# A change to a kernel

A Trainium2 kernel in raw Bass. Each change is traced through the code before it is run; then its result is given, and at the end why.

## The inputs

From the reference program:

~~~python
kernel_name = 'mk_recurrent_d2_jaxref_r8_cf61c7'
~~~

The reference program's inputs, by name, type and shape:

~~~text
L0_attn_x: float32 [1, 1024, 512]
L0_attn_Wqk_w: float32 [128, 512]
L0_attn_Wqk_b: float32 [128]
L0_attn_Wv_w: float32 [64, 512]
L0_attn_Wv_b: float32 [64]
L0_attn_Wo_w: float32 [512, 64]
L0_attn_Wo_b: float32 [512]
L0_ffn_W_base: float32 [512, 512]
L0_ffn_b_base: float32 [512]
L0_ffn_W_router: float32 [8, 512]
L0_ffn_A: float32 [8, 16, 512]
L0_ffn_B: float32 [8, 512, 16]
L1_attn_Wq: float32 [4096, 512]
L1_attn_Wk: float32 [1024, 512]
L1_attn_Wv: float32 [1024, 512]
L1_attn_Wo: float32 [512, 4096]
L1_attn_q_norm_w: float32 [128]
L1_attn_k_norm_w: float32 [128]
L1_ffn_w_up_codes: int32 [704512]
L1_ffn_w_up_absmax: float32 [11008]
L1_ffn_b_up: float32 [1376]
L1_ffn_w_up_lora_a: float32 [512, 16]
L1_ffn_w_up_lora_b: float32 [16, 1376]
L1_ffn_w_down_codes: int32 [704512]
L1_ffn_w_down_absmax: float32 [11008]
L1_ffn_b_down: float32 [512]
L1_ffn_w_down_lora_a: float32 [1376, 16]
L1_ffn_w_down_lora_b: float32 [16, 512]
~~~

## The kernel

This version passes the check below. Parts that the changes do not touch are left out, as marked.

~~~python
import math
import numpy as np
import concourse.bass as bass
from concourse import mybir
from contextlib import ExitStack
F32 = mybir.dt.float32
F32R = mybir.dt.float32r
I32 = mybir.dt.int32
ALU = mybir.AluOpType
ACT = mybir.ActivationFunctionType
AX = mybir.AxisListType
P = 128
TOK, D = 1024, 512
NT, KT = TOK // P, D // P
H0, E0 = 8, 8
NEXP, RANK0 = 8, 16
HKV, GRP, HD = 8, 4, 128
FF, RANK1 = 1376, 16
FT = -(-FF // P)
LN_EPS, RMS_EPS = 1e-5, 1e-6
WQK_H, WQK_L = 0, 2048
WBASE_H, WBASE_L = 4096, 6144
NVAR = 256
WVAR_H, WVAR_L = 8192, 9216
# ... lines 25 to 35 left out
PT = 16384
OT = 19456
ARENA = 21504
FW_HI = (0, 2, 10, 16, 3, 8, 18, 20, 22, 12, 14)
FW_LO = (1, 5, 11, 17, 4, 9, 19, 21, 23, 13, 24)
X2 = 6144
BU, AD, AU, BD = 12288, 13696, 15104, 15616
STACK = 96
C_ID = 0
C_TRI = C_ID + P
C_MASK = C_TRI + NEXP * NEXP
C_BQK = C_MASK + 4
C_QKW = C_BQK + 4
C_BUP = C_QKW + 2
C_SLOPE = C_BUP + FT
C_ISL = C_SLOPE + HKV * GRP
C_EXP = C_ISL + HKV * 5
NCONST = C_EXP + 9
R_BV, R_BO, R_BB = 0, 64, 64 + D
NROWS = 64 + 2 * D
# ... lines 56 to 59 left out
LINES = [(NF4[2 * k + 1] - NF4[2 * k], NF4[2 * k] - 2 * k * (NF4[2 * k + 1] - NF4[2 * k])) for k in range(8)]
DQN = 704
NDQ = FT * 1024 // DQN
# ... lines 63 to 72 stand in the diff
DELTA_AT = {0: (3,), 1: (4,), 2: (5,), 3: (6,), 4: (7,), 5: (8,), 6: (9, 10)}
# ... lines 74 to 81 stand in the diff
           + [("WO", t) for t in range(EARLY, NT)] + [("PQ", 1)]):
    W_AT[_x] = len(W_AT)
FILL_X = 24
BASE_PRE = 6
_b = [("B", 0, m) for m in range(3 * KT)]
FILL = {0: _b[BASE_PRE:10], 1: _b[10:] + [("HN", 0)], 11: [("XB", 0)]}
for _t in range(1, NT):
    _b, _x = [("B", _t, m) for m in range(3 * KT)], 3 * _t - (1 if _t < EARLY else 0)
# ... lines 90 to 134 left out
def slot_items(n):
# ... lines 136 to 202 left out
    put("QK", when=s2)
    ffn(STEPS - 2, ("FH", 0))
    ffn(STEPS - 1, ("FH", 1), "UP")
    put("E", "DB")
# ... lines 207 to 213 stand in the diff
        ("LA", 5), ("LS", 6), ("WO", 7), ("PQ", 0), ("VL", 3), ("SC", 3), ("KT", 2), ("XT", 5), ("LA", 6),
        ("LS", 7), ("KV", 4), ("KT", 3), ("XT", 6), ("VL", 4), ("SQ", 0), ("LA", 7), ("KV", 5), ("SC", 4),
        ("QT", 0), ("XT", 7), ("VL", 5), ("KT", 4), ("KV", 6), ("SC", 5), ("PQ", 1), ("KT", 5), ("KV", 7),
        ("VL", 6), ("SC", 6), ("KT", 6), ("S0", 0), ("VL", 7), ("SC", 7), ("KT", 7), ("SQ", 1), ("QT", 1)]
KV_FREE = {}
for _x in TAIL:
    if _x[0] in ("VL", "SC"):
# ... lines 221 to 224 left out
for _x in TAIL:
    if _x[0] in ("OS", "OH", "XT", "KT", "QT"):
# ... lines 227 to 274 left out
AT, T_LAST, S_END, W_END, PV_END, NCHUNK = _tables()
# ... lines 276 to 295 left out
def hold(eng, sem, value, passed):
    eng.wait_ge(sem, value)
    if not isinstance(value, int):
        eng.sem_inc(passed, 1)
class Tally:
    def __init__(self, eng, sem, passed):
        self.eng, self.sem, self.passed, self.base, self.n = eng, sem, passed, 0, 0
    def done(self, ins):
        ins.then_inc(self.sem, 1)
        self.n += 1
    def settle(self):
        hold(self.eng, self.sem, self.base + self.n, self.passed)
    def link(self, ins):
        self.done(ins)
        self.settle()
# ... lines 311 to 313 left out
def program(nc, x, w0, w1, codes, absmax, lora, consts, rows, rel, out):
    with ExitStack() as ctx:
        def sb(name, shape, dt=F32):
            return ctx.enter_context(nc.sbuf_tensor(name, shape, dt))
        def sem(name):
            return ctx.enter_context(nc.semaphore(name))
# ... lines 320 to 322 left out
        R = sb("R", [P, ARENA], F32R)
        G = sb("G", [P, NT * D])
# ... lines 325 to 328 left out
        REL = sb("REL", [P, TOK])
        RAW = sb("RAW", [P, 2, RAWC])
        QN = sb("QN", [P, 5 * HD])
        VS = sb("VS", [P, 4, HD])
        DQ = sb("DQ", [P, 4, DQN])
        C = sb("C", [P, NCONST])
        JUNK = sb("JUNK", [P, 10, HD], mybir.dt.bfloat16)
        NM = sb("NM", [P, 8])
        SM = sb("SM", [P, 8])
        RI = sb("RI", [P, 8])
        SQ = sb("SQ", [P, 2, 5])
        SQB = sb("SQB", [P, 2, 5])
        SQC = sb("SQC", [P, 2, 5])
# ... lines 342 to 352 stand in the diff
        MS = sb("MS", [P, 5])
        BQ = sb("BQ", [P, 4])
        RS = sb("RS", [P, 2, 8])
        ON = sb("ON", [P, 2, P])
        LA = DQ[:, :, :].rearrange("p a n -> p (a n)")
        HN = LA[:, 0:1024]
        ROWS = LA[:, 1536:1536 + NROWS]
        PBF = PB[:, :]
        CMP = K2F[:, 2048:3072].rearrange("p (a n) -> p a n", a=2)
# ... lines 362 to 367 stand in the diff
        X1 = [REL[:, 0:D], REL[:, D:2 * D], QN[:, 0:D], VS[:, :, :].rearrange("p a n -> p (a n)")] + XS
        X1N = [TMP[2], TMP[3], TMP[2], TMP[3]] + XN
        KN = [QN[:, 4 * HD:5 * HD]] + [K2F[:, 3072 + k * P:3200 + k * P] for k in range(3)]
        SUMS = [CMP[:, 0, :], CMP[:, 1, :], LA[:, 1024:1536], LA[:, 0:512]]
        SHF = K2F[:, 3584:4096]
        CODES = DQ[:, 0, :].bitcast(I32)
        RAWF = RAW[:, :, :].rearrange("p a n -> p (a n)")
        VSF = VS[:, :, :].rearrange("p a n -> p (a n)")
        STAGE = [RAWF[:, 0:1024], REL[:, :], PBF[:, 0:1024], PBF[:, 1024:2048]]
        IDENT = C[:, C_ID:C_ID + P]
        S = [ctx.enter_context(nc.psum_tensor(f"S{k}", [P, 1024], F32)) for k in range(2)]
        T = [ctx.enter_context(nc.psum_tensor(f"T{k}", [P, 512], F32)) for k in range(2)]
        VB = ctx.enter_context(nc.psum_tensor("VB", [P, 512], F32))
# ... lines 381 to 386 stand in the diff
        in_absmax = sem("in_absmax")
        in_lora = sem("in_lora")
        in_fw = [sem(f"in_fw{k}") for k in range(4)]
# ... lines 390 to 393 left out
        t_full = sem("t_full")
        t_act = sem("t_act")
        t_free = sem("t_free")
# ... lines 397 to 407 left out
        masks_ready = sem("masks_ready")
# ... lines 409 to 422 left out
        vf_clear = sem("vf_clear")
        exp_done = sem("exp_done")
        probs_ready = sem("probs_ready")
        w_high = sem("w_high")
        split = sem("split")
# ... lines 428 to 430 left out
        squares = sem("squares")
        inv_ready = sem("inv_ready")
        qk_ready = sem("qk_ready")
# ... lines 434 to 439 stand in the diff
        kv_high = sem("kv_high")
        kv_free = sem("kv_free")
        q0_full = sem("q0_full")
# ... lines 443 to 445 left out
        row_ready = sem("row_ready")
        row_exp = sem("row_exp")
# ... lines 448 to 453 left out
        dq_scaled = sem("dq_scaled")
# ... lines 455 to 469 left out
        p_passed = sem("p_passed")
# ... lines 471 to 480 left out
            if kind != "K":
                return r(base + a, n)
            return r(base + k * 1536, 1536).rearrange("p (k n) -> p k n", k=2)[:, :, 512:768]
# ... lines 484 to 489 stand in the diff
            a = u % 4 if u < 4 else u - 6
            return S[a // 2][:, a % 2 * D:(a % 2 + 1) * D]
        def kv_psum(b, lo, hi):
            k, o = kv_bank(b)
            return S[k][:, o + lo:o + hi]
        def tile(block):
            return R[:, block * 1024:(block + 1) * 1024] if block < 21 else K2[:, (block - 21) * 1024:(block - 20) * 1024]
# ... lines 497 to 502 left out
        def r(off, n, p=P):
            return R[0:p, off:off + n]
        def rf(off, n, p=P):
            return R[0:p, off:off + n].bitcast(F32)
        @block.sync
        def _(sp):
            sp.dma_start(C[:, :], consts).then_inc(in_const, 16)
# ... lines 510 to 529 stand in the diff
            def w1_src(kind, g, group, k):
                rows_ = w1[(2 * g + group) * P:(2 * g + group + 1) * P, :] if isinstance(g, int) \
                    else w1[bass.ds(g * (2 * P) + group * P - 1, P + 1), :][1:P + 1, :] if group \
# ... lines 533 to 537 left out
            def w1_load(kind, group, k, q):
                q = QL1 + q
                sp.wait_ge(split, q - 1)
                sp.dma_start(raw_view(kind, q), w1_src(kind, 0, group, k)).then_inc(in_raw[q % 2], 16)
            def w1_first(kind, group, k):
                w1_load(kind, group, k, C_PRO[kind, group, k])
            def w1_next(kind, g, i, k):
# ... lines 545 to 547 left out
                sp.wait_ge(split, at(g, i, ("CH", kind, k)) + (QL1 - 1))
                sp.dma_start(raw_view(kind, q), w1_src(kind, g, group, k)).then_inc(in_raw[q % 2], 16)
            for t in range(EARLY):
                sp.dma_start(X1[t], x[t * P:(t + 1) * P, :]).then_inc(in_x[t], 16)
            def store_x1(t):
                sp.wait_ge(x1_ready, t + 1)
                sp.dma_start(x1_dram[t * P:(t + 1) * P, :], X1[t]).then_inc(out_x1[t % 4], 16)
# ... lines 555 to 564 left out
            for t in range(EARLY, NT):
                sp.dma_start(X1[t], x[t * P:(t + 1) * P, :]).then_inc(in_x[t % 4], 16)
# ... lines 567 to 592 left out
            def slot(g, i):
# ... lines 594 to 630 left out
                if known == STEPS - 1:
                    sp.wait_ge(s_free, S_END - S_PRO)
                    load_tile(1)
                    sp.wait_ge(t_full, AT[STEPS - 2, "last"] + 1)
                    load_tile(2)
                    load_tile(3)
                if jj == 0 and not (isinstance(g, int) and known == 0):
                    sp.wait_ge(dq_scaled, g * 4 + (i // 4 + 1))
# ... lines 639 to 644 left out
            sp.wait_ge(t_full, AT[STEPS - 1, "last"] + 1)
# ... lines 646 to 650 left out
            sp.wait_ge(dq_scaled, NDQ + 1)
# ... lines 652 to 674 left out
        def _(pool):
            e = nc.gpsimd
# ... lines 677 to 685 stand in the diff
                if bias:
                    ch.link(root)
                    ch.link(e.tensor_tensor(NB[:, k:k + 1], MV[:, k, 0:1], RSTD[:, k:k + 1], ALU.mult))
                    root = e.tensor_scalar(NB[:, k:k + 1], NB[:, k:k + 1], -1.0, 0.0, ALU.mult, ALU.add)
                root.then_inc(rstd_ready, 1)
            def divide(m, a, L, count, scale):
# ... lines 692 to 694 left out
                e.tensor_scalar(pb(m, a, 0, L), pb(m, a, 0, L), RI[:, k:k + 1], scale,
                                ALU.mult, ALU.mult).then_inc(probs_ready, 1)
# ... lines 697 to 703 left out
            def inverse_k(b):
                hold(pool, squares0, b + 1, p_passed)
                ch.link(e.tensor_scalar(SQK[:, 1, b:b + 1], SQK[:, 0, b:b + 1], 1.0 / HD, RMS_EPS, ALU.mult, ALU.add))
                e.tensor_tensor(SQK[:, 2, b:b + 1], SQK[:, 1, b:b + 1], C[:, C_EXP:C_EXP + 1], ALU.pow)\
                    .then_inc(k0_inv, 1)
            hold(pool, in_const, 16, p_passed)
            e.memset(VF[:, :, :, :], 0.0).then_inc(vf_clear, 1)
            hold(pool, vf_clear, 1, p_passed)
            e.memset(VF[:, :, :, E0:E0 + 1], 1.0).then_inc(vf_clear, 1)
# ... lines 713 to 728 stand in the diff
            ch.link(e.tensor_tensor(c1, c1, tri, ALU.mult))
            ch.link(e.tensor_tensor(CMP[:, 0, :], CMP[:, 0, :], CMP[:, 1, :], ALU.add))
            w = CMP[:, 0, :].rearrange("p (n j) -> p n j", j=NEXP)
            h4, h2 = (CMP[:, 1, 0:256].rearrange("p (n j) -> p n j", j=4), CMP[:, 1, 256:384].rearrange("p (n j) -> p n j", j=2))
            ch.link(e.tensor_tensor(h4, w[:, :, 0:4], w[:, :, 4:8], ALU.add))
            ch.link(e.tensor_tensor(h2, h4[:, :, 0:2], h4[:, :, 2:4], ALU.add))
# ... lines 735 to 737 left out
            for t in range(NT):
                hn = HN[:, t * P:(t + 1) * P].rearrange("p (n r) -> p n r", r=RANK0)
                weight = RT[:, 7, t * NEXP:(t + 1) * NEXP].unsqueeze(2).to_broadcast([P, NEXP, RANK0])
                e.tensor_tensor(hn, hn, weight, ALU.mult).then_inc(hn_ready, 1)
            def shift0(u):
# ... lines 743 to 745 left out
                hi = r(PT, 16)
                ch.link(e.tensor_copy(hi, MX[:, :]))
                hi = hi.bitcast(F32).rearrange("p (b h) -> p b h", b=4)
# ... lines 749 to 751 left out
            def add_bias0(t):
                hold(pool, w_free, W_AT["F", t] + 1, p_passed)
                g = G[:, t * D:(t + 1) * D]
                e.tensor_tensor(g, g, ROWS[:, R_BB:R_BB + D], ALU.add).then_inc(y_ready, 1)
            def gate0(t):
# ... lines 757 to 759 left out
                e.tensor_tensor(g, g, TMP[t % 2], ALU.add).then_inc(gate_done, 1)
            def w1_low(kind, group, k):
                q = QL1 + C_PRO[kind, group, k]
                hold(pool, w_high, q + 1, p_passed)
                hold(pool, w_full, W_AT["F", NT - 1] + 1, p_passed)
                e.tensor_tensor(w1_view(kind, k, W_L), raw_view(kind, q), w1_view(kind, k, W_H).bitcast(F32),
# ... lines 766 to 772 stand in the diff
                if x == FILL_X:
                    gate0(NT - 1)
# ... lines 775 to 837 left out
            def add_x1(u):
# ... lines 839 to 842 left out
                e.tensor_tensor(xx, xx, G[:, u * D:(u + 1) * D], ALU.add).then_inc(out_done, 1)
# ... lines 844 to 848 left out
        def _(act):
            e = nc.scalar
            act.wait_ge(in_const, 16)
            def high_xt(k, t):
# ... lines 853 to 865 stand in the diff
                e.activation(TMP[2 + i % 2], bank[:, :], ACT.Identity, bias=BQ[:, blk:blk + 1],
                             scale=MS[:, 2:3] if blk < 2 else MS[:, 4:5]).then_inc(qk_part, 1)
                e.activation(r(PT + i % 2 * 512, 512), bank[:, :], ACT.Identity, bias=C[:, C_BQK + blk:C_BQK + blk + 1])\
                    .then_inc(t_act, 1)
            def qk(i, blk, nt):
# ... lines 871 to 888 stand in the diff
            for i in range(4, 8):
                qk(i, *QK_THEN[i - 3])
            def exp0(x, p):
# ... lines 892 to 894 left out
                e.activation(PT0[x % 2][:, p * 1024:(p + 1) * 1024], S[p][:, :], ACT.Exp).then_inc(st_exp, 1)
            def high_hn(g):
# ... lines 897 to 900 left out
                e.activation(r(OT + g * 1024, 512), (VB, WB)[g][:, :], ACT.Copy).then_inc((xa_high, xb_high)[g], 1)
            def tanh0(t):
# ... lines 903 to 905 left out
                e.activation(TMP[t % 2], G[:, t * D:(t + 1) * D], ACT.Tanh, scale=0.5).then_inc(y_tanh, 1)
            def sums0(u):
# ... lines 908 to 910 left out
                e.activation(SUMS[u], VB[:, :], ACT.Copy).then_inc(sums_ready, 1)
            def w1_high(kind, group, k):
                q = QL1 + C_PRO[kind, group, k]
                act.wait_ge(in_raw[q % 2], 16 * (q // 2 + 1))
                e.activation(w1_view(kind, k, W_H), raw_view(kind, q), ACT.Copy).then_inc(w_high, 1)
            def high_on(t, k, full, high):
# ... lines 917 to 919 left out
                e.activation(r(PT + 1024 + t % 2 * 256, P), T[k % 2][:, 0:P], ACT.Copy).then_inc(high, 1)
            high_hn(0)
            for x in range(NBX):
                for it in unit_items(x):
# ... lines 924 to 927 left out
                    elif it[0] == "HN":
                        t = it[1]
                        act.wait_ge(w_full, W_AT["F", t] + 1)
                        e.activation(G[:, t * D:(t + 1) * D], WB[:, :], ACT.Copy).then_inc(w_free, 1)
# ... lines 932 to 935 left out
                    elif it[0] == "XT":
                        k, t = M_AT[it], it[1]
                        act.wait_ge(m_full, k + 1)
                        e.activation(XT[:, 0, :, t * P:(t + 1) * P], T[k % 2][:, :].rearrange("p (k n) -> p k n", k=KT),
                                     ACT.Copy).then_inc(m_high, 1)
# ... lines 941 to 947 left out
            def sum_squares(m, full, count, bank):
                act.wait_ge(full, count)
# ... lines 950 to 952 left out
            def squares_k(m, tcount, tk):
                act.wait_ge(t_full, tcount)
                e.activation(JUNK[:, m % 2 * 5 + 4, :], tk[:, 0:HD], ACT.Square, accum_out=SQ[:, m % 2, 4:5]).then_inc(squares, 1)
                e.activation(VS[:, (m - 2) % 4, :], tk[:, HD:2 * HD], ACT.Copy).then_inc(t_act, 1)
            def high_q(m, tq, bq):
                act.wait_ge(t_full, tq)
                e.activation(r(QT + m % 2 * 1024, 512), bq[:, :], ACT.Copy, scale=QKW[:, 0:1]).then_inc(t_act, 1)
            def high_k(group, b, tk, bk):
                act.wait_ge(t_full, tk)
                e.activation(kv(group, b * P, P), bk[:, 0:P], ACT.Copy, scale=QKW[:, 1:2]).then_inc(t_act, 1)
            def exp1(m, a, L, count):
                act.wait_ge(s_free, count)
                k = m % 2 * 4 + a
# ... lines 966 to 972 stand in the diff
                    act.wait_ge(pv_done, PV_BASE)
                e.activation(X1N[t], X1[t], ACT.Identity, bias=NB[:, k:k + 1], scale=RSTD[:, k:k + 1]).then_inc(xn_ready, 1)
            for x in TAIL:
                kind, b = x
                if kind == "OS":
                    act.wait_ge(t_act, T_AT[x])
                    act.sem_inc(t_act, 1)
# ... lines 980 to 987 left out
                elif kind == "KV":
# ... lines 989 to 991 left out
                    e.activation(kv(0, 2 * TOK + b * P, P), kv_psum(b, HD, 2 * HD), ACT.Copy).then_inc(kv_high, 1)
# ... lines 993 to 1002 left out
            def lines(g, i, part):
                jj = i % 4
                todo = {(1, 0): (0, 1), (1, 1): (2,), (2, 0): (3, 4), (2, 1): (5,), (3, 0): (6,), (3, 1): (7,)}
                for ln in todo.get((jj, part), ()):
# ... lines 1007 to 1013 left out
                    if ln == 1:
                        act.wait_ge(dq_scaled, chunk + 1)
                    sc, bi = LINES[ln]
                    e.activation(DQ[:, to, :], CODES, ACT.Copy, scale=sc, bias=bi).then_inc(line, 1)
            def slot(g, i):
# ... lines 1019 to 1021 left out
                for it in slot_items(known):
# ... lines 1023 to 1057 left out
                    elif it[0] == "FA":
# ... lines 1059 to 1061 left out
                        e.activation(r(dst, n, STACK), T[AT[known, it] % 2][0:STACK, 0:n], ACT.Copy).then_inc(t_act, 1)
                    elif it == "FB":
                        act.wait_ge(in_lora, 16 * 12)
                        e.activation(r(BU, FT * P, STACK), RAWF[0:STACK, 0:FT * P], ACT.Copy).then_inc(stack_high, 1)
                        e.activation(r(BD, D, STACK), VSF[0:STACK, :], ACT.Copy).then_inc(stack_high, 1)
# ... lines 1067 to 1074 left out
            def high_tile(j):
                act.wait_ge(delta_added, 2 * max(j, FT - 1 if j == FT - 2 else 0) + 2)
                e.activation(tile(FW_HI[j]), STAGE[j % 4], ACT.Copy).then_inc(fw_high, 1)
            def relu(u):
                k, j = up_at(u), u % FT
                act.wait_ge(t_full, k + 1)
                if u >= 2:
                    act.wait_ge(t_free, up_at(u - 2) + 1)
                if u == FT - 1:
                    act.wait_ge(pad_set, 1)
                e.activation(PBF[:, 2048 + u % 2 * 512:2560 + u % 2 * 512], T[k % 2][:, :], ACT.Relu,
                             bias=C[:, C_BUP + j:C_BUP + j + 1]).then_inc(t_act, 1)
            def tanh1(u):
# ... lines 1088 to 1090 left out
                e.activation(DQ[:, u % 4, 0:D], y_psum(u), ACT.Tanh, scale=0.5).then_inc(y_tanh, 1)
            slots(act, slot)
            relu(1)
            act.wait_ge(t_act, T_LAST)
            act.sem_inc(t_act, 1)
# ... lines 1096 to 1105 left out
                tanh1(tt)
        @block.vector
        def _(dve):
# ... lines 1109 to 1119 stand in the diff
                    .then_inc(xn_ready, 1)
            def low_xt(k, t):
                dve.wait_ge(t_act, k + 1)
# ... lines 1123 to 1160 stand in the diff
                dst = (QS if blk < 2 else KS) + blk % 2 * 1024 + nt * 512
                e.scalar_tensor_tensor(r(dst, 512), rf(PT + i % 2 * 512, 512), high, TMP[2 + i % 2], ALU.mult, ALU.add)\
                    .then_inc(t_free, 1)
            def qk(i, blk, nt):
# ... lines 1165 to 1176 stand in the diff
            def by_e(k):
# ... lines 1178 to 1208 stand in the diff
            e.tensor_tensor(CMP[:, 0, :].rearrange("p (t e j) -> p t e j", e=NEXP, j=NEXP), pj, pe_, ALU.is_gt)\
# ... lines 1210 to 1227 stand in the diff
            ch.settle()
            ch.done(e.tensor_tensor(by_e(7), by_e(6), over_e(RT[:, 3, 32:40]), ALU.mult))
            dve.wait_ge(max_done, 16)
            rows_ = SHF.rearrange("p (b h n) -> p b h n", b=4, h=HEADS)
            hi = r(PT + 1024, 16)
            ch.link(e.tensor_copy(hi, MX[:, :]))
            e.tensor_scalar(RT[:, 7, :], RT[:, 7, :], 2.0, None, ALU.mult).then_inc(combine_ready, 1)
            hi = hi.bitcast(F32).rearrange("p (b h) -> p b h", b=4)
# ... lines 1236 to 1249 left out
            def add_shift(u):
# ... lines 1251 to 1253 left out
                e.tensor_tensor(r(q, 512), T[k % 2][:, :], rf(q, 512), ALU.add).then_inc(m_free, 1)
# ... lines 1255 to 1260 left out
            def normalise(t, k, full, free):
# ... lines 1262 to 1267 left out
                elif t >= 6:
                    dve.wait_ge(t_full, T_AT["OH", t - 2] + 1)
                inv = RS[:, t % 2, :].unsqueeze(2).to_broadcast([P, H0, E0])
                e.scalar_tensor_tensor(on[:, :, 0, :], sums[:, :, 0:E0], -1.0 / math.sqrt(H0 * E0), inv,
                                       ALU.mult, ALU.mult).then_inc(on_ready, 1)
# ... lines 1273 to 1353 left out
            def bias_max(m, a, L, scount, bank):
                hold(dve, s_full, scount, v_passed)
                k = m % 2 * 4 + a
                e.tensor_tensor_reduce(out=pb(m, a, 0, L), in0=bank[:, 0:L], in1=REL[:, TOK - L:TOK],
                                       scale=SLC[:, a:a + 1], scalar=3.0e38, op0=ALU.add, op1=ALU.min,
# ... lines 1359 to 1507 left out
            def split_up(u):
                k, o = up_at(u), X2 + u % 2 * 1024
                src = PBF[:, 2048 + u % 2 * 512:2560 + u % 2 * 512]
# ... lines 1511 to 1521 left out
            def result(u):
                dve.wait_ge(y_ready, NT + u + 1)
                g = G[:, u * D:(u + 1) * D]
                e.scalar_tensor_tensor(g, DQ[:, u % 4, 0:D], 0.5, g, ALU.mult, ALU.mult).then_inc(y_scaled, 1)
# ... lines 1526 to 1529 left out
            dve.wait_ge(t_full, T_LAST + 1)
            dve.wait_ge(t_free, T_LAST)
            e.tensor_tensor(G[:, 4 * D:5 * D], G[:, 4 * D:5 * D], T[T_LAST % 2][:, :], ALU.add).then_inc(t_free, 1)
            for u in range(2 * FT):
# ... lines 1534 to 1536 left out
                if u == 0:
                    dve.wait_ge(in_absmax, NDQ * 16)
                    e.tensor_tensor(DQ[:, 1, :], DQ[:, 1, :], DQ[:, 3, :], ALU.mult).then_inc(dq_scaled, 1)
# ... lines 1540 to 1551 left out
        def _(pe):
            e = nc.tensor
            def mm3(dst, lh, ll, rh, rl, start, stop):
                e.matmul(dst, lh, rh, start=start, stop=False)
                e.matmul(dst, lh, rl, start=False, stop=False)
                return e.matmul(dst, ll, rh, start=False, stop=stop)
            def xt(half, kt, a, n):
                return XT[:, half, kt, a:a + n]
            def ring(k):
                if isinstance(k, int) and k < 2:
                    return
                pe.wait_ge(t_free, k - 1)
            def transpose_x(k, t, count):
                ring(k)
                turn_x(k, XN[t % 4], count, t_full)
            def turn_x(k, xn, count, full):
                pe.wait_ge(xn_ready, count)
                for kt in range(KT):
# ... lines 1570 to 1577 stand in the diff
                for kt in range(KT):
                    c = kt * 512 + blk * P
                    last = mm3(T[k % 2][:, :], r(WQK_H + c, P), r(WQK_L + c, P), xt(0, kt, nt * 512, 512),
# ... lines 1581 to 1593 stand in the diff
            def max0(p):
                qb, heads = p // 2, (p % 2 * 2, p % 2 * 2 + 1)
                if p:
                    pe.wait_ge(max_done, 2 * p)
                for c in range(2):
                    for h in heads:
                        b = slice(h * 32, h * 32 + 32)
                        last = e.matmul(S[h % 2][:, c * 512:(c + 1) * 512], R[b, QS + qb * P:QS + (qb + 1) * P],
                                        R[b, KS + c * 512:KS + (c + 1) * 512], start=True, stop=True)
                        if c:
                            last.then_inc(s_full, 1)
            def base_part(t, m):
                if m == 0 and t:
                    pe.wait_ge(w_free, W_AT["F", t])
# ... lines 1608 to 1636 stand in the diff
            def mring(k):
                if k >= 2:
                    pe.wait_ge(m_free, k - 1)
                else:
                    pe.wait_ge(t_free, T_OUT - 1 + k)
# ... lines 1642 to 1648 left out
            def max1(u, j):
# ... lines 1650 to 1652 left out
                if k == 1:
                    pe.wait_ge(t_free, T_OUT)
                for i in range(2):
                    b, blk, tok = rows0(u, heads[i])
# ... lines 1657 to 1659 left out
            def keys0(x, p):
# ... lines 1661 to 1667 left out
                for h in (2 * p, 2 * p + 1):
                    b, blk, tok = rows0(u, h)
# ... lines 1670 to 1859 left out
            def slot(g, i):
# ... lines 1861 to 1863 left out
                for it in slot_items(known):
# ... lines 1865 to 1872 left out
                    elif it[0] == "T":
# ... lines 1874 to 1879 left out
                        bank = T[AT[known, it] % 2]
# ... lines 1881 to 1976 left out
def kernel(**inputs):
# ... lines 1978 to 1983 left out
    qk = a["L0_attn_Wqk_w"].reshape(H0, E0, 2, D)
    bqk = a["L0_attn_Wqk_b"].reshape(H0, E0, 2)
    stacked, bias = [], []
# ... lines 1987 to 1995 left out
    w0 = np.concatenate([tiles(w_qk), tiles(w_var), tiles(a["L0_ffn_W_base"].T), w_exp, w_o], 1)
# ... lines 1997 to 2035 left out
    rows = np.broadcast_to(np.concatenate([a["L0_attn_Wv_b"], a["L0_attn_Wo_b"], a["L0_ffn_b_base"]]), (P, NROWS))
# ... lines 2037 to 2047 left out
~~~

## The check

Each version is built for the chip and then run in the instruction-level simulator with its race detector on. The run must end, and the outputs must be finite and agree with the reference within bounds. A version can fail by a data race, a semaphore race, a deadlock, NaN or inf, wrong values, a read of memory that it has not written, or a refusal by the build. The simulator fills memory that was never written with NaN and refuses most reads of bytes that still belong to an earlier tile.

## Change 1, to the kernel above

~~~diff
--- before.py
+++ after.py
@@ -63,10 +63,10 @@
 RAWC = 768
 def _cut(src, hi, lo, n, step):
     return [(src + a, hi + a, lo + a, min(step, n - a)) for a in range(0, n, step)]
-L0_CHUNKS = (_cut(0, WQK_H, WQK_L, 2048, RAWC) + _cut(2048, WVAR_H, WVAR_L, KT * NVAR, 512)
+L0_CHUNKS = (_cut(2048, WVAR_H, WVAR_L, KT * NVAR, 512) + _cut(0, WQK_H, WQK_L, 2048, RAWC)
              + _cut(3072, WBASE_H, WBASE_L, 2048, RAWC) + _cut(5120, WEXP_H, WEXP_L, 512, 512)
              + _cut(5632, WO0_H, WO0_L, 512, 512))
-W0_QK, W0_VAR, W0_BASE, W0_EXP, W0_O = 3, 5, 8, 9, 10
+W0_VAR, W0_QK, W0_BASE, W0_EXP, W0_O = 2, 5, 8, 9, 10
 NL0 = len(L0_CHUNKS)
 QL1 = NL0
 L_LA, L_LB, L_DLA, L_DLB = 0, 512, 1920, 3328
@@ -74,8 +74,14 @@
 QK_FIRST = ((0, 0), (2, 0), (2, 1))
 QK_THEN = ((1, 0), (3, 0), (3, 1), (0, 1), (1, 1))
 T_A = {}
-for _x in ([("QK",) + x for x in QK_FIRST] + [("VAR", t) for t in range(NT)] + [("QK",) + x for x in QK_THEN]):
-    T_A[_x] = NT + len(T_A)
+for _x in ([("X", t) for t in range(7)] + [("QK", 0, 0), ("X", 7), ("QK", 2, 0), ("QK", 2, 1)] + [("QK",) + x for x in QK_THEN]):
+    T_A[_x] = len(T_A)
+LN_PE = ("X0", "X1", "X2", "V0", "X3", "V1", "X4", "V2", "X5", "V3", "X6", "V4", "Q0", "X7", "Q1", "Q2")
+LN_ACT = ("W0", "A0", "W1", "A1", "X0", "A2", "X1", "W2", "A3", "V0", "X2", "W3", "A4", "V1", "X3", "A5", "V2", "W4", "X4",
+          "A6", "V3", "X5", "A7", "V4", "X6", "Q0", "X7", "Q1", "Q2", "V5", "W5", "V6", "W6", "V7", "W7", "W8", "W9")
+LN_DVE = ("S0", "S1", "N0", "S2", "N1", "S3", "X0", "N2", "X1", "S4", "N3", "V0", "X2", "S5", "N4", "V1", "X3", "S6", "N5", "V2",
+          "X4", "S7", "N6", "V3", "X5", "N7", "V4", "X6", "Q0", "X7", "Q1", "Q2")
+LN_POOL = ("R0", "R1", "W0", "R2", "W1", "R3", "W2", "R4", "W3", "R5", "W4", "R6", "R7", "W5", "W6", "W7", "W8", "W9")
 EARLY = 4
 W_AT = {}
 for _x in ([("F", t) for t in range(EARLY)] + [("XB", 0)] + [("F", t) for t in range(EARLY, NT)] + [("WO", t) for t in range(EARLY)]
@@ -207,7 +213,7 @@
     ffn(STEPS - 2, ("FL", 0))
     ffn(STEPS - 1, ("FL", 1))
     return seq
-T_LN0, T_OUT = 0, 24
+T_OUT = 16
 TAIL = [("KV", 0), ("OS", 4), ("KV", 1), ("VL", 0), ("OH", 4), ("OS", 5), ("KV", 2), ("VL", 1), ("WO", 4),
         ("OH", 5), ("OS", 6), ("KV", 3), ("SC", 0), ("LS", 4), ("WO", 5), ("OH", 6), ("OS", 7), ("VL", 2),
         ("SC", 1), ("KT", 0), ("LA", 4), ("LS", 5), ("WO", 6), ("OH", 7), ("SC", 2), ("KT", 1), ("XT", 4),
@@ -342,11 +348,11 @@
         INV = sb("INV", [P, 2, 5])
         SLC = sb("SLC", [P, 4])
         QKW = sb("QKW", [P, 2])
-        ST = sb("ST", [P, 2, 6])
-        MV = sb("MV", [P, 2, 2])
-        VE = sb("VE", [P, 2])
-        RSTD = sb("RSTD", [P, 2])
-        NB = sb("NB", [P, 2])
+        ST = sb("ST", [P, 8, 6])
+        MV = sb("MV", [P, 8, 2])
+        VE = sb("VE", [P, 8])
+        RSTD = sb("RSTD", [P, 8])
+        NB = sb("NB", [P, 8])
         SQK = sb("SQK", [P, 3, 8])
         MX = sb("MX", [P, 16])
         MH = sb("MH", [P, 2, 2, 16])
@@ -362,6 +368,8 @@
         RT = K2F[:, 3072:3584].rearrange("p (a n) -> p a n", a=8)
         XS = [PBF[:, t * D:(t + 1) * D] for t in range(4)]
         XN = [PBF[:, (4 + t) * D:(5 + t) * D] for t in range(4)]
+        X0 = XS + [G[:, t * D:(t + 1) * D] for t in range(4)]
+        W0_STAGE = [G[:, 2048:2816], G[:, 2816:3584], G[:, 3584:4096]]
         TMP = [PBF[:, (8 + t) * D:(9 + t) * D] for t in range(4)]
         PT0 = [PBF[:, k * HEADS * D:(k + 1) * HEADS * D] for k in range(2)]
         VF = K2F[:, 0:2048].rearrange("p (b h e) -> p b h e", b=NT, h=H0)
@@ -381,6 +389,9 @@
         WB = ctx.enter_context(nc.psum_tensor("WB", [P, 512], F32))
         in_const = sem("in_const")
         in_rows = sem("in_rows")
+        in_bv = sem("in_bv")
+        in_late = [sem(f"in_late{k}") for k in range(4)]
+        in_w0 = [sem(f"in_w0{k}") for k in range(3)]
         in_x = [sem(f"in_x{k}") for k in range(4)]
         in_raw = [sem(f"in_raw{k}") for k in range(2)]
         in_codes = sem("in_codes")
@@ -434,6 +445,10 @@
         var_ready = sem("var_ready")
         rstd_ready = sem("rstd_ready")
         xn_ready = sem("xn_ready")
+        nb_ready = sem("nb_ready")
+        var_full = sem("var_full")
+        var_act = sem("var_act")
+        var_free = sem("var_free")
         ones_set = sem("ones_set")
         bo_high = sem("bo_high")
         kv_full = sem("kv_full")
@@ -484,6 +499,9 @@
         def raw_view(kind, q):
             v = RAW[:, q % 2, 0:512]
             return v.rearrange("p (k n) -> p k n", k=2) if kind == "K" else v
+        def raw0(q):
+            n = L0_CHUNKS[q][3]
+            return W0_STAGE[q - 2][:, 0:n] if 2 <= q < W0_QK else RAW[:, q % 2, 0:n]
         def y_psum(u):
             if u in (4, 5):
                 return (VB, WB)[u - 4][:, :]
@@ -510,20 +528,25 @@
             for t in range(4):
                 sp.dma_start(XS[t], x[t * P:(t + 1) * P, :]).then_inc(in_x[t], 16)
             def raw(q, src, rows_=P):
-                if q >= 2:
-                    sp.wait_ge(split, q - 1)
+                sp.wait_ge(split, 2 if q < 7 else q - 1)
                 n = src.shape[-1]
                 sp.dma_start(RAW[0:rows_, q % 2, 0:n], src).then_inc(in_raw[q % 2], 16)
-            for q in range(2):
+            def first_chunk(q):
                 src, _, _, n = L0_CHUNKS[q]
-                raw(q, w0[:, src:src + n])
-            sp.dma_start(ROWS, rows).then_inc(in_rows, 16)
-            for t in range(4, NT):
-                sp.wait_ge(xn_ready, t - 3)
-                sp.dma_start(XS[t % 4], x[t * P:(t + 1) * P, :]).then_inc(in_x[t % 4], 16)
-                if t >= 5:
-                    src, _, _, n = L0_CHUNKS[t - 3]
-                    raw(t - 3, w0[:, src:src + n])
+                sp.dma_start(raw0(q), w0[:, src:src + n]).then_inc(in_raw[q] if q < 2 else in_w0[q - 2], 16)
+            def late_x(t):
+                sp.dma_start(X0[t], x[t * P:(t + 1) * P, :]).then_inc(in_late[t - 4], 16)
+            first_chunk(0)
+            first_chunk(1)
+            sp.dma_start(ROWS[:, 0:R_BO], rows[:, 0:R_BO]).then_inc(in_bv, 16)
+            late_x(4)
+            late_x(5)
+            first_chunk(2)
+            late_x(6)
+            late_x(7)
+            first_chunk(3)
+            first_chunk(4)
+            sp.dma_start(ROWS[:, R_BO:NROWS], rows[:, R_BO:NROWS]).then_inc(in_rows, 16)
             for q in range(5, NL0):
                 src, _, _, n = L0_CHUNKS[q]
                 raw(q, w0[:, src:src + n])
@@ -677,9 +700,9 @@
             ch = Tally(pool, p_chain, p_passed)
             def low_half(q, hi, lo, n, np_=P):
                 hold(pool, w_high, q + 1, p_passed)
-                e.tensor_tensor(r(lo, n, np_), RAW[0:np_, q % 2, 0:n], rf(hi, n, np_), ALU.subtract).then_inc(split, 1)
+                e.tensor_tensor(r(lo, n, np_), raw0(q), rf(hi, n, np_), ALU.subtract).then_inc(split, 1)
             def rstd(t, bias=False):
-                k = t % 2
+                k = t % NT
                 hold(pool, var_ready, t + 1, p_passed)
                 ch.link(e.tensor_scalar(VE[:, k:k + 1], MV[:, k, 1:2], 1.0, LN_EPS, ALU.mult, ALU.add))
                 root = e.tensor_tensor(RSTD[:, k:k + 1], VE[:, k:k + 1], C[:, C_EXP:C_EXP + 1], ALU.pow)
@@ -713,16 +736,13 @@
             hold(pool, vf_clear, 2, p_passed)
             e.memset(C[FF % P:P, C_BUP + FT - 1:C_BUP + FT], 1.0).then_inc(pad_set, 1)
             hold(pool, pad_set, 1, p_passed)
-            rstd(0)
-            rstd(1)
-            rstd(2)
-            for q in range(W0_VAR):
-                src, hi, lo, n = L0_CHUNKS[q]
-                low_half(q, hi, lo, n)
-                rstd(3 + q)
-            for q in range(W0_VAR, NL0):
-                src, hi, lo, n = L0_CHUNKS[q]
-                low_half(q, hi, lo, n)
+            for what, q in LN_POOL:
+                q = int(q)
+                if what == "R":
+                    rstd(q)
+                else:
+                    _, hi, lo, n = L0_CHUNKS[q]
+                    low_half(q, hi, lo, n)
             tri = C[:, C_TRI:C_TRI + 64].unsqueeze(1).to_broadcast([P, NT, 64])
             c1 = CMP[:, 1, :].rearrange("p (t n) -> p t n", t=NT)
             hold(pool, compared, 2, p_passed)
@@ -766,7 +786,7 @@
                                 ALU.subtract).then_inc(split, 1)
             def add_x(t):
                 hold(pool, w_free, W_AT["WO", t] + 1, p_passed)
-                hold(pool, in_x[t % 4], 16 * (t // 4 + 3), p_passed)
+                hold(pool, in_x[t % 4], 16 * (t // 4 + 2), p_passed)
                 e.tensor_tensor(X1[t], X1[t], G[:, t * D:(t + 1) * D], ALU.add).then_inc(x1_ready, 1)
             pool.wait_ge(in_rows, 16)
             for x in range(NBX):
@@ -853,13 +873,21 @@
                 act.wait_ge(t_full, k + 1)
                 e.activation(XT[:, 0, :, t * P:(t + 1) * P], T[k % 2][:, :].rearrange("p (k n) -> p k n", k=KT),
                              ACT.Copy).then_inc(t_act, 1)
-            def high_half(q, hi, n, np_=P, count=None):
-                act.wait_ge(in_raw[q % 2], 16 * (q // 2 + 1) if count is None else count)
-                e.activation(r(hi, n, np_), RAW[0:np_, q % 2, 0:n], ACT.Copy).then_inc(w_high, 1)
-            for t in range(NT):
-                high_xt(T_LN0 + t, t)
-                if t < W0_VAR:
-                    high_half(t, L0_CHUNKS[t][1], L0_CHUNKS[t][3])
+            def high_half(q, hi, n):
+                if 2 <= q < W0_QK:
+                    act.wait_ge(in_w0[q - 2], 16)
+                    act.sem_inc(in_raw[q % 2], 16)
+                else:
+                    act.wait_ge(in_raw[q % 2], 16 * (q // 2 + 1))
+                e.activation(r(hi, n), raw0(q), ACT.Copy).then_inc(w_high, 1)
+            def apply0(t):
+                act.wait_ge(nb_ready, t + 1)
+                if t >= 4:
+                    act.wait_ge(t_full, T_A["X", t - 4] + 1)
+                e.activation(XN[t % 4], X0[t], ACT.Identity, bias=NB[:, t:t + 1], scale=RSTD[:, t:t + 1]).then_inc(xn_ready, 1)
+            def high_var(t):
+                act.wait_ge(var_full, t + 1)
+                e.activation(HN[:, t * P:(t + 1) * P], (VB, WB)[t % 2][:, 64:192], ACT.Copy).then_inc(var_act, 1)
             def qk_halves(i, blk, bank):
                 if i >= 2:
                     act.wait_ge(t_free, T_A[("QK",) + (QK_FIRST + QK_THEN)[i - 2]] + 1)
@@ -871,18 +899,23 @@
                 k = T_A["QK", blk, nt]
                 act.wait_ge(t_full, k + 1)
                 qk_halves(i, blk, T[k % 2])
-            act.wait_ge(masks_ready, 5)
-            for i in range(3):
-                qk(i, *QK_FIRST[i])
-            for t in range(NT):
-                k = T_A["VAR", t]
-                act.wait_ge(t_full, k + 1)
-                e.activation(HN[:, t * P:(t + 1) * P], T[k % 2][:, 64:192], ACT.Copy).then_inc(t_act, 1)
-                if W0_VAR + t < NL0:
-                    high_half(W0_VAR + t, L0_CHUNKS[W0_VAR + t][1], L0_CHUNKS[W0_VAR + t][3])
+            e.activation(r(PT + 2560, P, 64), IDENT[0:64, :], ACT.Copy, scale=0.0, bias=1.0 / 32).then_inc(ones_set, 1)
+            for what, t in LN_ACT:
+                t = int(t)
+                if what == "W":
+                    high_half(t, L0_CHUNKS[t][1], L0_CHUNKS[t][3])
+                elif what == "A":
+                    apply0(t)
+                elif what == "X":
+                    high_xt(T_A["X", t], t)
+                elif what == "V":
+                    high_var(t)
+                else:
+                    if t == 0:
+                        act.wait_ge(masks_ready, 5)
+                    qk(t, *QK_FIRST[t])
             act.wait_ge(in_rows, 16)
             e.activation(r(PT + 2048, D, 64), ROWS[0:64, R_BO:R_BO + D], ACT.Copy).then_inc(bo_high, 1)
-            e.activation(r(PT + 2560, P, 64), IDENT[0:64, :], ACT.Copy, scale=0.0, bias=1.0 / 32).then_inc(ones_set, 1)
             act.wait_ge(row_ready, 1)
             e.activation(RT[:, 2, :], RT[:, 1, :], ACT.Exp).then_inc(row_exp, 1)
             qk(3, *QK_THEN[0])
@@ -966,7 +999,7 @@
                 e.activation(pb(m, a, 0, L), pb(m, a, 0, L), ACT.Exp, scale=-1.0, bias=NM[:, k:k + 1],
                              accum_out=SM[:, k:k + 1]).then_inc(exp_done, 1)
             def apply_act(t):
-                k = t % 2
+                k = t % NT
                 act.wait_ge(rstd_ready, NT + t + 1)
                 act.wait_ge(x1_ready, t + 1)
                 if t == EARLY:
@@ -1109,11 +1142,11 @@
             e = nc.vector
             ch = Tally(dve, v_chain, v_passed)
             def stats(t, src):
-                k = t % 2
+                k = t % NT
                 ch.link(e.bn_stats(ST[:, k, :], src))
                 e.bn_aggr(MV[:, k, :], ST[:, k, :]).then_inc(var_ready, 1)
             def apply(t, src, slot_):
-                k = t % 2
+                k = t % NT
                 dve.wait_ge(var_ready, t + 1)
                 dve.wait_ge(rstd_ready, t + 1)
                 e.tensor_scalar(slot_, src, MV[:, k, 0:1], RSTD[:, k:k + 1], ALU.subtract, ALU.mult)\
@@ -1123,38 +1156,6 @@
                 e.tensor_tensor(XT[:, 1, :, t * P:(t + 1) * P], T[k % 2][:, :].rearrange("p (k n) -> p k n", k=KT),
                                 XT[:, 0, :, t * P:(t + 1) * P].bitcast(F32), ALU.subtract).then_inc(t_free, 1)
             dve.wait_ge(in_const, 16)
-            ch.done(e.tensor_scalar(QKW[:, 0:1], C[:, C_QKW:C_QKW + 1], 1.0 / math.sqrt(HD), None, ALU.mult))
-            e.memset(CMP[:, 0, 0:8], 0.0).then_inc(dq_scaled, 1)
-            ch.done(e.tensor_copy(QKW[:, 1:2], C[:, C_QKW + 1:C_QKW + 2]))
-            ch.done(e.tensor_scalar(SLC[:, :], C[:, C_SLOPE:C_SLOPE + 4], -1.0, None, ALU.mult))
-            lq, lk = C[:, C_MASK + 1:C_MASK + 2], C[:, C_MASK + 3:C_MASK + 4]
-            ch.link(e.tensor_tensor(MS[:, 0:1], lq, lk, ALU.mult))
-            ch.done(e.tensor_tensor(MS[:, 1:2], C[:, C_MASK:C_MASK + 1], MS[:, 0:1], ALU.add))
-            ch.done(e.tensor_tensor(MS[:, 2:3], lq, MS[:, 0:1], ALU.subtract))
-            ch.done(e.tensor_tensor(MS[:, 3:4], C[:, C_MASK + 2:C_MASK + 3], MS[:, 0:1], ALU.add))
-            e.tensor_tensor(MS[:, 4:5], lk, MS[:, 0:1], ALU.subtract).then_inc(masks_ready, 1)
-            ch.settle()
-            dve.wait_ge(masks_ready, 1)
-            for blk in range(4):
-                b = C[:, C_BQK + blk:C_BQK + blk + 1]
-                if blk < 2:
-                    e.tensor_tensor(BQ[:, blk:blk + 1], b, MS[:, 2:3], ALU.mult).then_inc(masks_ready, 1)
-                else:
-                    e.scalar_tensor_tensor(BQ[:, blk:blk + 1], b, MS[:, 4:5], MS[:, 0:1], ALU.mult, ALU.add)\
-                        .then_inc(masks_ready, 1)
-            ch.done(e.memset(SHF, 0.0))
-            for t in range(NT + 2):
-                if t < NT:
-                    dve.wait_ge(in_x[t % 4], 16 * (t // 4 + 1))
-                    if t >= 2:
-                        dve.wait_ge(xn_ready, t - 1)
-                    stats(t, XS[t % 4])
-                if 1 <= t <= NT:
-                    if t >= 5:
-                        dve.wait_ge(t_full, t - 4)
-                    apply(t - 1, XS[(t - 1) % 4], XN[(t - 1) % 4])
-                if t >= 2:
-                    low_xt(t - 2, t - 2)
             def join_parts(i, blk, nt):
                 dve.wait_ge(qk_part, i + 1)
                 high = MS[:, 1:2] if blk < 2 else MS[:, 3:4]
@@ -1165,12 +1166,12 @@
                 dve.wait_ge(t_act, T_A["QK", blk, nt] + 1)
                 join_parts(i, blk, nt)
             def var(t):
-                k = T_A["VAR", t]
-                dve.wait_ge(t_act, k + 1)
-                ch.done(e.tensor_copy(RT[:, 0, t * 8:t * 8 + 8], T[k % 2][:, 192:200]))
-                e.tensor_tensor(VF[:, t, :, 0:E0], T[k % 2][:, 0:64].rearrange("p (h e) -> p h e", h=H0),
+                bank = (VB, WB)[t % 2]
+                dve.wait_ge(var_act, t + 1)
+                ch.done(e.tensor_copy(RT[:, 0, t * 8:t * 8 + 8], bank[:, 192:200]))
+                e.tensor_tensor(VF[:, t, :, 0:E0], bank[:, 0:64].rearrange("p (h e) -> p h e", h=H0),
                                 ROWS[:, R_BV:R_BV + 64].rearrange("p (h e) -> p h e", h=H0), ALU.add)\
-                    .then_inc(t_free, 1)
+                    .then_inc(var_free, 1)
             def max0(x):
                 dve.wait_ge(s_full, x + 1)
                 e.tensor_reduce(MX[:, x:x + 1], S[x % 2][:, :], AX.X, ALU.max, negate=True).then_inc(max_done, 1)
@@ -1178,31 +1179,72 @@
                 return RT[:, k, :].rearrange("p (t e) -> p t e", e=NEXP)
             def over_e(a):
                 return a.unsqueeze(2).to_broadcast([P, NT, NEXP])
-            qk(0, *QK_FIRST[0])
-            qk(1, *QK_FIRST[1])
-            qk(2, *QK_FIRST[2])
-            dve.wait_ge(in_rows, 16)
-            dve.wait_ge(vf_clear, 2)
-            var(0)
-            var(1)
-            for t in range(2, NT):
-                max0(t - 2)
-                var(t)
+            def set_masks():
+                ch.done(e.tensor_scalar(QKW[:, 0:1], C[:, C_QKW:C_QKW + 1], 1.0 / math.sqrt(HD), None, ALU.mult))
+                e.memset(CMP[:, 0, 0:8], 0.0).then_inc(dq_scaled, 1)
+                ch.done(e.tensor_copy(QKW[:, 1:2], C[:, C_QKW + 1:C_QKW + 2]))
+                ch.done(e.tensor_scalar(SLC[:, :], C[:, C_SLOPE:C_SLOPE + 4], -1.0, None, ALU.mult))
+                lq, lk = C[:, C_MASK + 1:C_MASK + 2], C[:, C_MASK + 3:C_MASK + 4]
+                ch.link(e.tensor_tensor(MS[:, 0:1], lq, lk, ALU.mult))
+                ch.done(e.tensor_tensor(MS[:, 1:2], C[:, C_MASK:C_MASK + 1], MS[:, 0:1], ALU.add))
+                ch.done(e.tensor_tensor(MS[:, 2:3], lq, MS[:, 0:1], ALU.subtract))
+                ch.done(e.tensor_tensor(MS[:, 3:4], C[:, C_MASK + 2:C_MASK + 3], MS[:, 0:1], ALU.add))
+                e.tensor_tensor(MS[:, 4:5], lk, MS[:, 0:1], ALU.subtract).then_inc(masks_ready, 1)
+                ch.settle()
+                dve.wait_ge(masks_ready, 1)
+                for blk in range(4):
+                    b = C[:, C_BQK + blk:C_BQK + blk + 1]
+                    if blk < 2:
+                        e.tensor_tensor(BQ[:, blk:blk + 1], b, MS[:, 2:3], ALU.mult).then_inc(masks_ready, 1)
+                    else:
+                        e.scalar_tensor_tensor(BQ[:, blk:blk + 1], b, MS[:, 4:5], MS[:, 0:1], ALU.mult, ALU.add)\
+                            .then_inc(masks_ready, 1)
+                ch.done(e.memset(SHF, 0.0))
+            for what, t in LN_DVE:
+                t = int(t)
+                if what == "S":
+                    dve.wait_ge(in_x[t] if t < 4 else in_late[t - 4], 16)
+                    stats(t, X0[t])
+                elif what == "N":
+                    dve.wait_ge(var_ready, t + 1)
+                    dve.wait_ge(rstd_ready, t + 1)
+                    e.scalar_tensor_tensor(NB[:, t:t + 1], MV[:, t, 0:1], -1.0, RSTD[:, t:t + 1], ALU.mult, ALU.mult)\
+                        .then_inc(nb_ready, 1)
+                elif what == "X":
+                    low_xt(T_A["X", t], t)
+                elif what == "V":
+                    if t == 0:
+                        dve.wait_ge(in_bv, 16)
+                        dve.wait_ge(vf_clear, 2)
+                    var(t)
+                else:
+                    qk(t, *QK_FIRST[t])
+                if what == "S" and t == 1:
+                    set_masks()
+            max0(0)
+            var(5)
+            max0(1)
+            var(6)
+            max0(2)
+            var(7)
+            max0(3)
             ch.settle()
             ch.done(e.tensor_reduce(RT[:, 3, 0:NT], by_e(0), AX.X, ALU.max))
+            max0(4)
+            ch.settle()
+            e.tensor_tensor(by_e(1), by_e(0), over_e(RT[:, 3, 0:NT]), ALU.subtract).then_inc(row_ready, 1)
+            max0(5)
+            qk(3, *QK_THEN[0])
+            dve.wait_ge(row_exp, 1)
+            ch.done(e.tensor_reduce(RT[:, 3, 8:16], by_e(2), AX.X, ALU.add))
             max0(6)
             ch.settle()
-            e.tensor_tensor(by_e(1), by_e(0), over_e(RT[:, 3, 0:NT]), ALU.subtract).then_inc(row_ready, 1)
+            ch.done(e.reciprocal(RT[:, 3, 16:24], RT[:, 3, 8:16]))
             max0(7)
-            dve.wait_ge(row_exp, 1)
-            ch.done(e.tensor_reduce(RT[:, 3, 8:16], by_e(2), AX.X, ALU.add))
-            max0(8)
-            ch.settle()
-            ch.done(e.reciprocal(RT[:, 3, 16:24], RT[:, 3, 8:16]))
-            qk(3, *QK_THEN[0])
             ch.settle()
             ch.done(e.tensor_tensor(by_e(4), by_e(2), over_e(RT[:, 3, 16:24]), ALU.mult))
-            max0(9)
+            qk(4, *QK_THEN[1])
+            max0(8)
             ch.settle()
             pj = by_e(4).unsqueeze(2).to_broadcast([P, NT, NEXP, NEXP])
             pe_ = by_e(4).unsqueeze(3).to_broadcast([P, NT, NEXP, NEXP])
@@ -1210,18 +1252,18 @@
                 .then_inc(compared, 1)
             e.tensor_tensor(CMP[:, 1, :].rearrange("p (t e j) -> p t e j", e=NEXP, j=NEXP), pj, pe_, ALU.is_equal)\
                 .then_inc(compared, 1)
+            max0(9)
+            qk(5, *QK_THEN[2])
             max0(10)
-            qk(4, *QK_THEN[1])
             max0(11)
+            qk(6, *QK_THEN[3])
             max0(12)
-            qk(5, *QK_THEN[2])
-            max0(13)
             dve.wait_ge(ranked, 1)
             ch.done(e.scalar_tensor_tensor(RT[:, 6, :], RT[:, 5, :], 1.5, RT[:, 4, :], ALU.is_lt, ALU.mult))
-            max0(14)
+            max0(13)
             ch.settle()
             ch.done(e.tensor_reduce(RT[:, 3, 24:32], by_e(6), AX.X, ALU.add))
-            qk(6, *QK_THEN[3])
+            max0(14)
             ch.settle()
             ch.done(e.reciprocal(RT[:, 3, 32:40], RT[:, 3, 24:32]))
             max0(15)
@@ -1570,8 +1612,6 @@
                     last = e.transpose(T[k % 2][:, kt * P:(kt + 1) * P], xn[:, kt * P:(kt + 1) * P], IDENT)
                 last.then_inc(full, 1)
             pe.wait_ge(in_const, 16)
-            for t in range(NT):
-                transpose_x(T_LN0 + t, t, t + 1)
             def qk(blk, nt):
                 k = T_A["QK", blk, nt]
                 ring(k)
@@ -1581,13 +1621,15 @@
                                xt(1, kt, nt * 512, 512), kt == 0, kt == KT - 1)
                 last.then_inc(t_full, 1)
             def var(t):
-                k = T_A["VAR", t]
-                ring(k)
+                pe.wait_ge(split, W0_VAR)
+                pe.wait_ge(t_free, T_A["X", t] + 1)
+                if t >= 2:
+                    pe.wait_ge(var_free, t - 1)
                 for kt in range(KT):
                     c = kt * NVAR
-                    last = mm3(T[k % 2][:, 0:NVAR], xt(0, kt, t * P, P), xt(1, kt, t * P, P), r(WVAR_H + c, NVAR),
+                    last = mm3((VB, WB)[t % 2][:, 0:NVAR], xt(0, kt, t * P, P), xt(1, kt, t * P, P), r(WVAR_H + c, NVAR),
                                r(WVAR_L + c, NVAR), kt == 0, kt == KT - 1)
-                last.then_inc(t_full, 1)
+                last.then_inc(var_full, 1)
             def rows0(u, h):
                 b = h * 32
                 return slice(b, b + 32), u % 2 * 1024, u // 2 * 512
@@ -1608,29 +1650,34 @@
                 kt, c = m // 3, m // 3 * 512
                 e.matmul(WB[:, :], xt(m % 3 // 2, kt, t * P, P), r((WBASE_H, WBASE_L, WBASE_H)[m % 3] + c, D),
                          start=m == 0, stop=False)
-            pe.wait_ge(split, W0_QK)
-            pe.wait_ge(t_free, NT)
-            qk(*QK_FIRST[0])
-            qk(*QK_FIRST[1])
-            qk(*QK_FIRST[2])
-            pe.wait_ge(split, W0_VAR)
-            var(0)
-            var(1)
+            for what, t in LN_PE:
+                t = int(t)
+                if what == "X":
+                    transpose_x(T_A["X", t], t, t + 1)
+                elif what == "V":
+                    var(t)
+                else:
+                    pe.wait_ge(split, W0_QK)
+                    pe.wait_ge(t_free, T_A["X", (3, 3, 7)[t]] + 1)
+                    qk(*QK_FIRST[t])
             pe.wait_ge(t_free, T_A["QK", 2, 1] + 1)
-            for t in range(2, NT):
-                if t % 2 == 0:
-                    max0(t // 2 - 1)
-                var(t)
+            max0(0)
+            var(5)
+            var(6)
+            max0(1)
+            var(7)
+            qk(*QK_THEN[0])
+            max0(2)
+            qk(*QK_THEN[1])
             max0(3)
-            qk(*QK_THEN[0])
             max0(4)
-            qk(*QK_THEN[1])
+            qk(*QK_THEN[2])
             max0(5)
-            qk(*QK_THEN[2])
+            qk(*QK_THEN[3])
             max0(6)
-            qk(*QK_THEN[3])
+            qk(*QK_THEN[4])
             max0(7)
-            qk(*QK_THEN[4])
+            pe.wait_ge(var_free, NT)
             pe.wait_ge(split, W0_BASE)
             for m in range(4):
                 base_part(0, m)
~~~

### Trace

1. Hunks in order.
- Chunk list: VAR first (q0, q1), QK next (q2..q4); W0_VAR=2, W0_QK=5.
- T_A renumbered: X0..X6=0..6, Q(0,0)=7, X7=8, Q(2,0)=9, Q(2,1)=10, QK_THEN=11..15; four order lists added; T_OUT 24 to 16.
- ST, MV, VE, RSTD, NB go from 2 slots to 8.
- X0[4..7] and W0_STAGE are views of G; new semaphores in_bv, in_late, in_w0, nb_ready, var_full, var_act, var_free; raw0 added.
- SP: late x and q2..q4 go to G without waits; ROWS is split in two DMAs.
- Pool: LN_POOL order; add_x count lowered by 16.
- ACT: normalisation moved here (apply0); high_var reads VB/WB; ones_set moved up.
- DVE: set_masks, LN_DVE, var from VB/WB, max0 interleaving.
- PE: LN_PE, var into VB/WB, max0/qk order.

2. Do the chunks fit their places? 1024/512 gives q0, q1; 2048/768 gives 768, 768, 512 as q2..q4; base is q5..q7, exp q8, o q9. NL0 stays 10, so QL1 does not move. W0_STAGE is G 2048:2816, 2816:3584, 3584:4096, widths 768, 768, 512: exact. X0[4..7] fill G 0:2048. No overlap.

3. RAW reuse: `sp.wait_ge(split, 2 if q < 7 else q - 1)`. q5 overwrites q1's slot and q6 overwrites q0's; split 2 means Pool finished W0 and W1, and each held w_high, so ACT's reads are over too. q7 waits for 6 (q5 split), q8 for 7, q9 for 8. Closed.

4. Can in_raw be met by the wrong increments? in_raw[1]: q1 gives 16, ACT's `act.sem_inc(in_raw[q % 2], 16)` at q3 makes 32, q5 makes 48; the wait for q5 is 16*(2+1)=48, the whole total. q7's DMA needs split 6, after q5 was used; its wait is 64. in_raw[0]: q0, q2, q4, q6 give 64 and q6 waits 64. The wait of 16 at q1 cannot be helped by q5, which waits for split 2. q10 then wants 16*6=96 on in_raw[0], with q8 at 80: consistent with the unchanged w1 loads.

5. in_x: DVE waits `in_x[t]` for 16 on t<4. The second DMA on it (X1 early) follows raw(7) on SP, which needs split 6; Pool's W5 stands after R7, which needs var_ready 8, so S0..S3 are done. add_x then wants 32 for t<4 and 48 for t>=4, matching one load fewer per semaphore.

6. T ring order. ACT's t_act items run X0..X6, Q0, X7, Q1, Q2; DVE's t_free items run the same; PE's t_full items the same. All equal T_A. VAR no longer counts in any of the three. QK_THEN is 11..15, and T_OUT=16 keeps even parity, so the bank chosen after it is unchanged. Any use of T_LN0 in the omitted lines cannot be seen.

7. Deadlock, first trips. SP issues all first loads without waiting. DVE S0, S1, then set_masks (own waits only), N0 needs R0. ACT W0, A0 (N0), W1, A1 (N1, R1). PE X0 after A0; ACT X0; DVE X0, N2 (R2 follows Pool's W0, which needs only ACT's W0). ACT A2, X1, W2, A3: N3 needs R3 after W1, and DVE's X1 needs ACT's X1, which precedes A3. PE X2 needs t_free 1, V0 needs split 2 and t_free 1. No cycle.

8. Middle trip. ACT W3, A4: DVE must pass V0 and X2 first, and ACT did both before A4; R4 needs W2. A5: DVE passes V1, X3 first, both earlier on ACT; R5 needs W3, earlier. A6: DVE passes V2, X4; ACT does V2, W4, X4 before A6; R6 needs W4. A7: DVE passes V3, X5; both precede A7. PE V2 needs var_free 1, V3 2, V4 3, each provided. PE Q0 needs split 5 (Pool W4), t_free 4 and, in its `ring`, t_free 6; X7 (k=8) needs t_free 7.

9. Last trips. PE max0(0), var5, var6, max0(1), var7; DVE max0(0), var5, max0(1), var6, max0(2). ACT V6 stands behind W5, whose DMA waits only for split 2; V7 stands behind W6, likewise. PE max0(1) needs max_done 2, which DVE reaches before var6. Then qk k=11 needs t_free 10; max0(2) needs max_done 4; k=12 needs 11; max0(3) needs 6 (DVE through max0(5)); k=13 needs 12, which DVE's qk(3) supplies after max0(5). ACT's qk(3) sits behind row_ready, which DVE issues after max0(4): available from PE max0(2). k=14 needs qk(4), before max0(8); k=15 needs qk(5), before max0(10); max0(7) needs max_done 14, met by max0(13). `ranked` needs Pool past W9, which depends on ACT's W9, before row_ready. All advance.

10. VB/WB, the new PSUM use. PE writes var(t) and increments var_full; ACT reads 64:192, increments var_act; DVE waits `var_act, t + 1` before its two reads, then var_free; PE waits `var_free, t - 1` before refilling the same bank. ACT and DVE therefore never read one bank together. base_part(0) starts in WB only after `pe.wait_ge(var_free, NT)`. An output of 256 fp32 stays in one 2 KiB bank, and the first matmul has start set, so stale bits are cleared as the Trainium skill's page "PSUM — Partial Sum Buffer" requires. No collision.

11. XN and NB. apply0(t) waits nb_ready t+1; DVE's N waited var_ready and rstd_ready, so RSTD is covered transitively, and X0's load by S. Overwriting XN[t%4] for t>=4 waits t_full of X(t-4), so PE has finished reading. NB = -mean*rstd and Identity with scale RSTD gives (x-mean)*rstd. Slot k=t%8 is distinct per tile; apply_act uses t%NT against Pool's index NT+t: equal.

12. Operand readiness in qk and var. Q0 and Q1 use tokens 0..511 and wait for X3 (t_free 4); Q2 uses 512..1023 and waits for X7 (t_free 9). max0(0) waits t_free 11; queries for p up to 7 lie in qb 0..3, the first 512 tokens. var reads ROWS 0:64 after in_bv; in the printed lines, later columns are read after in_rows by ACT and Pool. BQ is guarded by masks_ready 5; MS by ch.settle and masks_ready. ones_set reads IDENT after ACT's in_const wait.

13. G's second life: `e.activation(G[:, t * D:(t + 1) * D], WB` waits w_full, whose base parts need split 8, hence all of Pool's stage reads and R7; ACT's own reads stand before its W7, whose w_high 8 Pool waited for before split 8, so that wait covers them too. DVE's RT chain keeps a settle, or for exp on ACT the row_ready and row_exp waits, between each dependent pair: max, subtract, exp, sum, reciprocal, multiply, compare.

14. Space: the declared sizes grow by 144+48+72 = 264 bytes per partition; the total cannot be formed from the printed lines.

15. Weighing: no fault appeared. The riskiest new access is VB/WB shared by PE, ACT and DVE, closed by `pe.wait_ge(var_free, t - 1)` with `dve.wait_ge(var_act, t + 1)`. Next is the mixed DMA and ACT counting on in_raw, closed by the total equalling each wait. Residual doubt lies in omitted users of changed names. The forecast is a pass.

Verdict before the run: it passes the check (chance of passing: 84 in 100).

### Result

The version passed the check. It also gave the right result on a Trainium2 chip.

## Why change 1 passed

A near version deadlocked:

~~~text
DeadlockException: Deadlock detected!
simulate(): machine quiescent with 32 timeline(s) still parked — deadlock:
  core 0 I-2477: parked on SemWait { wait: SyncWait { sync_type: semaphore, id: 179, ant_name: Some("nb_ready"), wait_mode: sem_ge_imm, wait_value: Some(4), wait_reg: None }, receive_overhead_ns: 8 }
  core 0 I-467: parked on SemWait { wait: SyncWait { sync_type: semaphore, id: 176, ant_name: Some("var_ready"), wait_mode: sem_ge_imm, wait_value: Some(5), wait_reg: None }, receive_overhead_ns: 35 }
[cut]
~~~

From that version to this one:

~~~diff
--- before.py
+++ after.py
@@ -80,6 +80,6 @@
 LN_ACT = ("W0", "A0", "W1", "A1", "X0", "A2", "X1", "W2", "A3", "V0", "X2", "W3", "A4", "V1", "X3", "A5", "V2", "W4", "X4",
           "A6", "V3", "X5", "A7", "V4", "X6", "Q0", "X7", "Q1", "Q2", "V5", "W5", "V6", "W6", "V7", "W7", "W8", "W9")
-LN_DVE = ("S0", "S1", "N0", "S2", "N1", "S3", "X0", "N2", "X1", "V0", "S4", "N3", "X2", "V1", "S5", "N4", "X3", "V2", "S6",
-          "N5", "X4", "V3", "S7", "N6", "X5", "V4", "N7", "X6", "Q0", "X7", "Q1", "Q2")
+LN_DVE = ("S0", "S1", "N0", "S2", "N1", "S3", "X0", "N2", "X1", "S4", "N3", "V0", "X2", "S5", "N4", "V1", "X3", "S6", "N5", "V2",
+          "X4", "S7", "N6", "V3", "X5", "N7", "V4", "X6", "Q0", "X7", "Q1", "Q2")
 LN_POOL = ("R0", "R1", "W0", "R2", "W1", "R3", "W2", "R4", "W3", "R5", "W4", "R6", "R7", "W5", "W6", "W7", "W8", "W9")
 EARLY = 4
~~~

The easiest place to break is the hand-written order of `LN_DVE` against `LN_ACT`. On ACT, `"A3"` stands before `"V0"`. `apply0(3)` waits `nb_ready` for 4, which only DVE's `"N3"` supplies, and DVE's `"V0"` waits `var_act` for 1, which only ACT's `"V0"` supplies. So DVE must issue `"N3"` before its `"V0"`. The passing list has `"X1", "S4", "N3", "V0"`, and the same holds one tile on: `"N4"` before `"V1"`, with `"A4"` before `"V1"` on ACT.

The near version had `"X1", "V0", "S4", "N3"`. DVE then stops in `var(0)`; ACT stops in `apply0(3)`, the printed `nb_ready` wait of 4; Pool stops in `rstd(4)`, the printed `var_ready` wait of 5, since `"S4"` also stands behind `"V0"`. The two printed waits fit these exactly. DVE's own wait on `var_act` lies in the cut part, so that leg is likely, read from the code.

The deciding rule comes from the code: an engine's wait holds back everything later in its own list, so a wait must not stand ahead of the increment that its producer needs. The message confirms that such a cycle parks the engines.

The trace in hindsight. Steps 7 and 8 decided it: they walked the four order lists against each other, and step 8's check that DVE's V0 and X2 come before N4 while "ACT did both before A4" is the right kind of test. Step 7 cleared A3 through R3 and X1 but did not say that N3 stands ahead of V0 on DVE, which is the pair that broke the near version. Step 15 ranked the VB/WB sharing as riskiest instead. Step 6 left uses of `T_LN0` in omitted lines open, and step 14 left the space total open; the passing build and run settle both, and the chip run is separately reported right.

To carry over. When per-engine work is reordered by hand-written lists, check for each consumer wait that no earlier item on the producer's list needs an increment standing later on the consumer's own list, as `"N3"` must precede `"V0"` on DVE because `"A3"` precedes `"V0"` on ACT.
